# Last output tile: second FFN layer, residual add and store done in two column halves

A Trainium2 kernel in raw Bass, reviewed for correctness before it was run.

## The reference

~~~python
import numpy as np
import jax
import jax.numpy as jnp
def _softmax(x, axis=-1):
    return jax.nn.softmax(x, axis=axis)
def _gelu(x):
    return jax.nn.gelu(x, approximate=True)
def _silu(x):
    return jax.nn.silu(x)
def _sigmoid(x):
    return jax.nn.sigmoid(x)
def _layernorm(x, axis=-1, eps=1e-05):
    m = jnp.mean(x, axis=axis, keepdims=True)
    v = jnp.var(x, axis=axis, keepdims=True)
    return (x - m) / jnp.sqrt(v + eps)
def _scatter_add(tgt, idx, src, axis=0):
    return tgt.at[idx].add(src)
def _segment_sum(src, seg, n):
    return jax.ops.segment_sum(src, seg, n)
kernel_name = 'mk_xattn_ffn_d1_seqx_r2_3bedf5'
def setup_inputs(seed: int=0):
    np.random.seed(seed)
    _w = jnp.asarray
    def _rec_inputs():
        import jax
        import jax.numpy as jnp
        _rk = jax.random.key(seed)
        x = -0.0005207 + 1.001 * jax.random.normal(jax.random.fold_in(_rk, 1), (4, 2048, 512), jnp.float32)
        _lenS = 2048 - jax.random.randint(jax.random.fold_in(_rk, 7), (4,), 0, max(1, 2048 // 4) + 1, jnp.int32)
        _lenS2 = 154 - jax.random.randint(jax.random.fold_in(_rk, 8), (4,), 0, max(1, 154 // 4) + 1, jnp.int32)
        _ctx_1024P = jax.random.normal(jax.random.fold_in(_rk, 11), (4, 16, 512), jnp.float32)
        _ctx_1024c = jax.random.dirichlet(jax.random.fold_in(_rk, 511), 0.3 * jnp.ones((16,), jnp.float32), (4, 154))
        _ctx_1024t = jnp.einsum('bsk,bkd->bsd', _ctx_1024c, _ctx_1024P)
        _ctx_1024t = _ctx_1024t * jax.lax.rsqrt(jnp.mean(jnp.square(_ctx_1024t)) + 1e-12) * 0.953939
        ctx_1024 = -5.72187e-05 + 0.999849 * (_ctx_1024t + 0.3 * jax.random.normal(jax.random.fold_in(_rk, 611), (4, 154, 512), jnp.float32))
        return (x, ctx_1024)
    x, ctx_1024 = _rec_inputs()
    def _L0_xattn_setup():
        import jax, jax.numpy as jnp
        import numpy as np
        key = jax.random.key(seed)
        ks = jax.random.split(key, 5)
        b, n_q, n_kv = (16, 128, 2048)
        query_dim, context_dim, heads, dim_head = (512, 512, 16, 64)
        inner = heads * dim_head
        x = jax.random.normal(ks[0], (b, n_q, query_dim), dtype=jnp.float32)
        context = jax.random.normal(ks[1], (b, n_kv, context_dim), dtype=jnp.float32)
        Wq = jax.random.normal(ks[2], (query_dim, inner), dtype=jnp.float32) * query_dim ** (-0.5)
        Wkv = jax.random.normal(ks[3], (context_dim, 2 * inner), dtype=jnp.float32) * context_dim ** (-0.5)
        Wout = jax.random.normal(ks[4], (inner, query_dim), dtype=jnp.float32) * inner ** (-0.5)
        bout = jnp.zeros((query_dim,), dtype=jnp.float32)
        return {'x': x, 'context': context, 'Wq': Wq, 'Wkv': Wkv, 'Wout': Wout, 'bout': bout}
    _L0_xattn_all = _L0_xattn_setup()
    _L0_xattn_in = {k: v for k, v in _L0_xattn_all.items() if k in ('Wq', 'Wkv', 'Wout', 'bout')}
    del _L0_xattn_all
    def _L0_ffn_setup():
        import jax, jax.numpy as jnp
        import numpy as np
        EPS = 1e-05
        def act_quant(x):
            scale = 127.0 / jnp.clip(jnp.max(jnp.abs(x), axis=-1, keepdims=True), EPS, None)
            xq = jnp.clip(jnp.round(x * scale), -128.0, 127.0)
            return (xq, scale)
        def weight_quant(w):
            scale = 1.0 / jnp.clip(jnp.mean(jnp.abs(w)), EPS, None)
            wq = jnp.clip(jnp.round(w * scale), -1.0, 1.0)
            return (wq, scale)
        def qlinear(x, w, b):
            xq, sx = act_quant(x)
            wq, sw = weight_quant(w)
            y = jnp.einsum('bsd,hd->bsh', xq, wq) / (sx * sw)
            return y + b
        def layernorm(x, gamma, beta):
            mu = jnp.mean(x, axis=-1, keepdims=True)
            var = jnp.mean(jnp.square(x - mu), axis=-1, keepdims=True)
            return (x - mu) * jax.lax.rsqrt(var + EPS) * gamma + beta
        key = jax.random.key(seed)
        ks = jax.random.split(key, 6)
        dim, hidden = (512, 2048)
        B, S = (4, 1024)
        x = jax.random.normal(ks[0], (B, S, dim), dtype=jnp.float32)
        w1 = jax.random.normal(ks[1], (hidden, dim), dtype=jnp.float32) * (1.0 / np.sqrt(dim))
        b1 = jnp.zeros((hidden,), dtype=jnp.float32)
        w2 = jax.random.normal(ks[2], (dim, hidden), dtype=jnp.float32) * (1.0 / np.sqrt(hidden))
        b2 = jnp.zeros((dim,), dtype=jnp.float32)
        gamma = jnp.ones((dim,), dtype=jnp.float32)
        beta = jnp.zeros((dim,), dtype=jnp.float32)
        return {'x': x, 'w1': w1, 'b1': b1, 'w2': w2, 'b2': b2, 'gamma': gamma, 'beta': beta}
    _L0_ffn_all = _L0_ffn_setup()
    _L0_ffn_in = {k: v for k, v in _L0_ffn_all.items() if k in ('w1', 'b1', 'w2', 'b2', 'gamma', 'beta')}
    del _L0_ffn_all
    return {'x': x, 'ctx_1024': ctx_1024, 'L0_xattn_Wq': _L0_xattn_in['Wq'], 'L0_xattn_Wkv': _L0_xattn_in['Wkv'], 'L0_xattn_Wout': _L0_xattn_in['Wout'], 'L0_xattn_bout': _L0_xattn_in['bout'], 'L0_ffn_w1': _L0_ffn_in['w1'], 'L0_ffn_b1': _L0_ffn_in['b1'], 'L0_ffn_w2': _L0_ffn_in['w2'], 'L0_ffn_b2': _L0_ffn_in['b2'], 'L0_ffn_gamma': _L0_ffn_in['gamma'], 'L0_ffn_beta': _L0_ffn_in['beta']}
def reference(x, ctx_1024, L0_xattn_Wq, L0_xattn_Wkv, L0_xattn_Wout, L0_xattn_bout, L0_ffn_w1, L0_ffn_b1, L0_ffn_w2, L0_ffn_b2, L0_ffn_gamma, L0_ffn_beta):
    import jax
    import jax.numpy as jnp
    def _L0_xattn_ref(x, context, Wq, Wkv, Wout, bout):
        import jax, jax.numpy as jnp
        import numpy as np
        heads, dim_head = (16, 64)
        b, n_q, _ = x.shape
        n_kv = context.shape[1]
        scale = dim_head ** (-0.5)
        q = x @ Wq
        kv = context @ Wkv
        k, v = jnp.split(kv, 2, axis=-1)
        def split_heads(t):
            bb, n, _ = t.shape
            return t.reshape(bb, n, heads, dim_head).transpose(0, 2, 1, 3)
        q, k, v = map(split_heads, (q, k, v))
        i_idx = jnp.arange(n_q)[:, None]
        j_idx = jnp.arange(n_kv)[None, :]
        mask = j_idx % n_q == i_idx
        sim = jnp.einsum('bhid,bhjd->bhij', q, k) * scale
        max_neg = -jnp.finfo(sim.dtype).max
        sim = jnp.where(mask[None, None, :, :], sim, max_neg)
        attn = jax.nn.softmax(sim, axis=-1)
        out = jnp.einsum('bhij,bhjd->bhid', attn, v)
        out = out.transpose(0, 2, 1, 3).reshape(b, n_q, heads * dim_head)
        return out @ Wout + bout
    def _L0_ffn_ref(x, w1, b1, w2, b2, gamma, beta):
        import jax, jax.numpy as jnp
        import numpy as np
        EPS = 1e-05
        def act_quant(x):
            scale = 127.0 / jnp.clip(jnp.max(jnp.abs(x), axis=-1, keepdims=True), EPS, None)
            xq = jnp.clip(jnp.round(x * scale), -128.0, 127.0)
            return (xq, scale)
        def weight_quant(w):
            scale = 1.0 / jnp.clip(jnp.mean(jnp.abs(w)), EPS, None)
            wq = jnp.clip(jnp.round(w * scale), -1.0, 1.0)
            return (wq, scale)
        def qlinear(x, w, b):
            xq, sx = act_quant(x)
            wq, sw = weight_quant(w)
            y = jnp.einsum('bsd,hd->bsh', xq, wq) / (sx * sw)
            return y + b
        def layernorm(x, gamma, beta):
            mu = jnp.mean(x, axis=-1, keepdims=True)
            var = jnp.mean(jnp.square(x - mu), axis=-1, keepdims=True)
            return (x - mu) * jax.lax.rsqrt(var + EPS) * gamma + beta
        h = layernorm(x, gamma, beta)
        h = qlinear(h, w1, b1)
        h = jax.nn.gelu(h, approximate=False)
        out = qlinear(h, w2, b2)
        return out
    x = x + _L0_xattn_ref(_layernorm(x, axis=-1), ctx_1024, L0_xattn_Wq, L0_xattn_Wkv, L0_xattn_Wout, L0_xattn_bout)
    x = x + _L0_ffn_ref(_layernorm(x, axis=-1), L0_ffn_w1, L0_ffn_b1, L0_ffn_w2, L0_ffn_b2, L0_ffn_gamma, L0_ffn_beta)
    return x
_drawn_inputs = setup_inputs
def setup_inputs(seed=0):
    import zlib
    import numpy as np
    out = dict(_drawn_inputs(seed))
    spreads = {'L0_xattn_bout': (0.0, 0.1),
     'L0_ffn_b1': (0.0, 0.1),
     'L0_ffn_b2': (0.0, 0.1),
     'L0_ffn_gamma': (1.0, 0.2),
     'L0_ffn_beta': (0.0, 0.307)}
    factors = {}
    for name, (base, spread) in spreads.items():
        noise = np.random.default_rng([zlib.crc32(name.encode()), seed]).standard_normal(out[name].shape)
        drawn = base * np.exp(spread * noise) if base else spread * noise
        out[name] = jnp.asarray(drawn.astype(out[name].dtype))
    for name, factor in factors.items():
        out[name] = (out[name] * factor).astype(out[name].dtype)
    return out
~~~

## The kernel before

This version passed the check below.

Parts that the change does not touch are left out, as marked.

~~~python
import concourse.bass as bass
from concourse import mybir
from contextlib import ExitStack
FP32 = mybir.dt.float32
BF16 = mybir.dt.bfloat16
I16 = mybir.dt.int16
I8 = mybir.dt.int8
ALU = mybir.AluOpType
ACT = mybir.ActivationFunctionType
AX = mybir.AxisListType
P = 128
B, S, D = 4, 2048, 512
HID = 2048
KV = 154
INNER = 1024
T = B * S // P
KD, KI = D // P, INNER // P
HALF = HID // 2
TAIL = KV - P
NT = B * TAIL
NB = NT + B
WELEMS = HID * D
XS = 16
XC = D + P
NJ = HID // (2 * P)
LAG = 3
EPS = 1e-5
QMAX = 127.0
def block_program(nc, x, ctxm_d, ctxt_d, wvT, wout_d, bout, w1T, b1, w2T, b2, gamma, beta, ctx_b0, out, tail_rows, b1_pieces):
    es = ExitStack()
    with es:
        def sb(name, shape, dt=FP32):
            return es.enter_context(nc.sbuf_tensor(name, shape, dt))
        def ps(name, shape, dt=FP32):
            return es.enter_context(nc.psum_tensor(name, shape, dt))
        def sem(name):
            return es.enter_context(nc.semaphore(name))
        w1q = sb("w1q", [P, KD, HID], BF16)
        w2q = sb("w2q", [P, 2 * NJ, D], BF16)
        gamma_b = sb("gamma_b", [P, D])
        beta_b = sb("beta_b", [P, D])
# ... lines 42 to 44 left out
        attn = sb("attn", [P, 3 * B, D])
        xr = sb("xr", [P, XS, D])
        hx = sb("hx", [P, 3, 2, D])
        xq = sb("xq", [P, 2, 2, XC], BF16)
# ... lines 49 to 51 left out
        hT8 = sb("hT8", [P, 2, HID], I8)
        hqT = sb("hqT", [P, 2, NJ, 2, P], BF16)
        stat6 = sb("stat6", [P, 8, 6])
        mv = sb("mv", [P, 8, 2])
# ... lines 56 to 64 left out
        hscale = sb("hscale", [P, 8])
        hdeq = sb("hdeq", [P, 8])
        neg_half = sb("neg_half", [P, 2])
        raw1 = sb("raw1", [P, KD, HID])
# ... lines 69 to 81 left out
        product = [hx[:, 2, 1, :], hx[:, 0, 0, :], hx[:, 0, 1, :]]
        mean_part = xr[:, 14, :]
        ones = hT_words[:, 0:P]
        tail_out = wout[0:NB, 6, :]
# ... lines 86 to 89 left out
        wv = hid[:, :, 0:HID].rearrange("p a (m n) -> p a m n", n=D)
        w2raw = [xr[:, 12:14, :], hq8[:, :, :].rearrange("p a n -> p (a n)").bitcast(FP32).rearrange("p (e n) -> p e n", e=2)]
        hqT_words = [hqT[:, a, :, :, :].rearrange("p j e t -> p (j e t)").bitcast(FP32).rearrange("p (e n) -> p e n", e=2)
                     for a in range(2)]
        w2raw += [hqT_words[0], xr[:, 14:16, :], hqT_words[1]] + [wout[:, 2 * a:2 * a + 2, :] for a in range(3)]
        p1 = ps("p1", [P, HID])
        py = ps("py", [P, 2, D])
        pab = ps("pab", [P, HALF])
        pa, pb = pab[:, 0:D], pab[:, D:HALF]
# ... lines 99 to 112 left out
        tail_done, tail_copied, tail_stored = sem("tail_done"), sem("tail_copied"), sem("tail_stored")
        mean_done, mean_copied = sem("mean_done"), sem("mean_copied")
        attn_done, attn_copied = sem("attn_done"), sem("attn_copied")
        attn_spread = [sem(f"attn_spread{b}") for b in range(B)]
        wabs_dve, wround_dve = sem("wabs_dve"), sem("wround_dve")
        wabs_act = [sem(f"wabs_act{j}") for j in range(2)]
        wsum_done = [sem(f"wsum_done{j}") for j in range(2)]
        wtotal_done = [sem(f"wtotal_done{j}") for j in range(2)]
        wmean_done = [sem(f"wmean_done{j}") for j in range(2)]
        wscale_done = [sem(f"wscale_done{j}") for j in range(2)]
        wround_act = [sem(f"wround_act{j}") for j in range(2)]
        wq_ready = [sem(f"wq_ready{j}") for j in range(2)]
        x_loaded = [sem(f"x_loaded{r}") for r in range(XS)]
        y_stored = [sem(f"y_stored{r}") for r in range(XS)]
        x1_ready, xb_ready = sem("x1_ready"), sem("xb_ready")
        bn_done, stats_ready = sem("bn_done"), sem("stats_ready")
        var_e_done, rstd_ready = sem("var_e_done"), sem("rstd_ready")
        xgamma_done, xstd_done, xnormed = sem("xgamma_done"), sem("xstd_done"), sem("xnormed")
        xmax_done, xstep_done, xscale_ready = sem("xmax_done"), sem("xstep_done"), sem("xscale_ready")
        xdeq_ready, rrows_ready = sem("xdeq_ready"), sem("rrows_ready")
        rr_done = [sem(f"rr_done{a}") for a in range(3)]
        xround_done, xq_ready = sem("xround_done"), sem("xq_ready")
        xT_landed = [sem(f"xT_landed{i}") for i in range(4)]
        ffn1_done, gelu_done = sem("ffn1_done"), sem("gelu_done")
        hmax_half, hmax_done = sem("hmax_half"), sem("hmax_done")
        hstep_done, hscale_ready, hdeq_ready = sem("hstep_done"), sem("hscale_ready"), sem("hdeq_ready")
        hround_done = sem("hround_done")
        hT_landed = [sem(f"hT_landed{i}") for i in range(4)]
        hcast_dve, hcast_act = sem("hcast_dve"), sem("hcast_act")
        ffn2_done, y_ready = sem("ffn2_done"), sem("y_ready")
        row_banks = [pa, pb, pa, py[:, 1, :]]
        def hidden_pair(t, h):
            return [p1[:, 0:HALF], p1[:, HALF:HID], pab[:, :]][(2 * (t - 6) + h if t >= 6 else h) % 3]
        def hidden_bank(t, g):
            return hidden_pair(t, g // 2)[:, (g % 2) * D:(g % 2 + 1) * D]
        def live(t):
            return 0 <= t < T
        def col(t_, t, n=1):
            return t_[:, t % 8:t % 8 + n]
        def xtile(t, n=1):
            return xr[:, t % XS:t % XS + n, :]
        def htile(t, n=1):
            return hx[:, (t // 2) % 3, t % 2:t % 2 + n, :]
        def w_raw(j, n):
            return raw1[:, :, n * D:(n + 1) * D] if j == 0 else w2raw[n]
        def w_q(j, n):
            return w1q[:, :, n * D:(n + 1) * D] if j == 0 else w2q[:, 2 * n:2 * n + 2, :]
        block = es.enter_context(nc.Block())
        @block.sync
        def _(sp):
            def load_x(t):
                if t >= XS:
                    sp.wait_ge(y_stored[t % XS], 16 * (t // XS))
                elif t >= 12:
                    sp.wait_ge(wround_act[1], 1 if t < 14 else 4)
                sp.dma_start(xr[:, t % XS, :], x[t * P:(t + 1) * P, :]).then_inc(x_loaded[t % XS], 16)
            def load_wv(m):
                sp.dma_start(wv[:, m // 4, m % 4, :], wvT[m * P:(m + 1) * P, :]).then_inc(chunk_loaded[m], 16)
            def load_w1(i):
                k, h = i // 2, i % 2
                sp.dma_start(raw1[:, k, h * HALF:(h + 1) * HALF], w1T[k * P:(k + 1) * P, h * HALF:(h + 1) * HALF])\
                    .then_inc(w1_loaded[i], 16)
            def load_w2(j):
                if j == 3:
                    sp.wait_ge(mean_done, 1)
                if j == 5:
                    sp.wait_ge(wvo_done, KD)
                sp.dma_start(w2raw[j], w2T[j * 2 * P:(j + 1) * 2 * P, :].rearrange("(p e) n -> p e n", e=2))\
                    .then_inc(w2_loaded[j], 16)
            def load_ctx_b0():
                sp.dma_start(ctx_rows, ctx_b0[0:P, :]).then_inc(ctx_b0_loaded, 16)
                sp.dma_start(ctx_end, ctx_b0[P:KV, :]).then_inc(ctx_b0_loaded, 16)
            def load_ctx():
                sp.dma_start(ctxt[:, :, 0:NT], ctxt_d.rearrange("(k p) n -> p k n", p=P)).then_inc(ctxt_loaded, 16)
                for k in range(KD):
                    sp.dma_start(ctxm[k], ctxm_d[k * P:(k + 1) * P, :]).then_inc(ctxm_loaded, 16)
            def load_b1():
                sp.dma_start(b1f, b1.rearrange("(p n) -> p n", n=P)).then_inc(b1_loaded, 16)
            def store_b1():
                sp.wait_ge(b1_split, 5)
                sp.dma_start(b1_pieces.rearrange("b a (p n) -> p (b a) n", n=P), b1p.rearrange("p b a n -> p (b a) n")).then_inc(b1_stored, 16)
            def load_b1_rows():
                sp.wait_ge(const_set, 4)
                sp.wait_ge(b1_stored, 16)
                for g in range(4):
                    sp.dma_start(b1rows[32 * g:32 * g + 12, :], b1_pieces.rearrange("b a n -> (b a) n")[:, g * D:(g + 1) * D])\
                        .then_inc(b1_rows, 16)
            def store(t):
                sp.wait_ge(y_ready, t + 1)
                sp.dma_start(out[t * P:(t + 1) * P, :], xr[:, t % XS, :]).then_inc(y_stored[t % XS], 16)
            def spread_tail(b):
                mean = tail_rows[NT + b, :]
                sp.dma_start(attn[0:TAIL, 3 * b + 1, :], tail_rows[b * TAIL:(b + 1) * TAIL, :])\
                    .then_inc(attn_spread[b], 16)
                sp.dma_start(attn[TAIL:P, 3 * b + 1, :], mean.partition_broadcast(P - TAIL))\
                    .then_inc(attn_spread[b], 16)
                if b:
                    sp.dma_start(attn[:, 3 * b + 2, :], mean.partition_broadcast(P)).then_inc(attn_spread[b], 16)
            def transpose_x(t):
                u = t // 2
                sp.wait_ge(xq_ready, t + 1)
                sp.wait_ge(rrows_ready, t + 1)
                if u >= 2:
                    sp.wait_ge(ffn1_done, 2 * (2 * (u - 2) + 2))
                sp.dma_start_transpose(xqT[:, u % 2, t % 2, :, :], xq[:, u % 2, t % 2, :])\
                    .then_inc(xT_landed[t % 4], 16)
            def transpose_h(t):
                sp.wait_ge(hround_done, t + 1)
                if t >= 2:
                    sp.wait_ge(hcast_dve, t - 1)
                    sp.wait_ge(hcast_act, t - 1)
                sp.dma_start_transpose(hT8[:, t % 2, :].bitcast(I16).rearrange("p (j n) -> p j n", j=NJ),
                                       hq8[:, t % 2, :].bitcast(I16)).then_inc(hT_landed[t % 4], 16)
            load_ctx_b0()
            load_b1()
            sp.dma_start(gamma_b[:, :], gamma.partition_broadcast(P)).then_inc(gamma_loaded, 16)
            load_wv(0)
            load_wv(1)
            load_wv(2)
# ... lines 232 to 279 left out
            load_x(14)
            transpose_h(1)
            load_x(15)
            transpose_h(2)
            sp.wait_ge(tail_copied, 1)
            sp.dma_start(tail_rows, tail_out).then_inc(tail_stored, 16)
            store(0)
            transpose_x(6)
            transpose_x(7)
            transpose_h(3)
            load_x(16)
            transpose_h(4)
            sp.wait_ge(tail_stored, 16)
            sp.wait_ge(attn_copied, B)
            spread_tail(1)
            store(1)
            for s in range(6, T + LAG + 2):
                if s % 2 == 1:
                    for t in (s + 1, s + 2):
                        if live(t):
                            transpose_x(t)
                if live(s - LAG - 1):
                    store(s - LAG - 1)
                if live(s - 1):
                    transpose_h(s - 1)
                if live(s + 11):
                    load_x(s + 11)
                if s in (6, 7, 8):
                    spread_tail((s - 4) % B)
            for r in range(XS):
                sp.wait_ge(y_stored[r], 16 * (T // XS))
        @block.gpsimd
        def _(pool):
            pool.memset(ones[:, :], 1.0).then_inc(const_set, 1)
            pool.memset(neg_half[:, :], -0.5).then_inc(const_set, 1)
            pool.memset(rr[:, :, :, :], 0.0).then_inc(const_set, 1)
            pool.memset(b1rows[:, :], 0.0).then_inc(const_set, 1)
            def top(v):
                return v.bitcast(BF16).rearrange("p (n two) -> p n two", two=2)[:, :, 1]
            def split_b1():
                pool.wait_ge(b1_loaded, 16)
                pool.tensor_copy(b1p[:, 0, :, :], top(b1f).unsqueeze(1).broadcast_to([16, 4, P])).then_inc(b1_split, 1)
                pool.tensor_tensor(b1res[:, 0, :], b1f, top(b1f), ALU.subtract).then_inc(b1_split, 1)
                pool.wait_ge(b1_split, 2)
                pool.tensor_copy(b1p[:, 1, :, :], top(b1res[:, 0, :]).unsqueeze(1).broadcast_to([16, 4, P])).then_inc(b1_split, 1)
                pool.tensor_tensor(b1res[:, 1, :], b1res[:, 0, :], top(b1res[:, 0, :]), ALU.subtract).then_inc(b1_split, 1)
                pool.wait_ge(b1_split, 4)
                pool.tensor_copy(b1p[:, 2, :, :], top(b1res[:, 1, :]).unsqueeze(1).broadcast_to([16, 4, P])).then_inc(b1_split, 1)
            def add_attention(t, n):
                r, b = (t + 2) % 16, (t + 2) // 16 % B
                for i in range(n):
                    pool.wait_ge(x_loaded[(t + i) % XS], 16 * (t // XS + 1))
                if r < 2:
                    pool.wait_ge(attn_copied, (4, 1, 2, 3)[b])
                    pool.wait_ge(attn_spread[b], 48 if b else 32)
                    a = attn[:, 3 * b + r:3 * b + r + n, :]
                elif n == 2:
                    a = attn[:, 3 * b + 2:3 * b + 3, :].broadcast_to([P, 2, D])
                else:
                    a = attn[:, 3 * b + 2:3 * b + 3, :]
                pool.tensor_tensor(xtile(t, n), xtile(t, n), a, ALU.add).then_inc(x1_ready, n)
            def inverse_std(t, n):
                pool.wait_ge(stats_ready, t + n)
                pool.tensor_scalar(col(var_e, t, n), mv[:, t % 8:t % 8 + n, 1], 1.0 + EPS, EPS * EPS,
                                   ALU.mult, ALU.add).then_inc(var_e_done, n)
                pool.wait_ge(var_e_done, t + n)
                pool.tensor_tensor(col(rstd, t, n), col(var_e, t, n), neg_half[:, 0:n], ALU.pow)\
                    .then_inc(rstd_ready, n)
            def add_beta(t, n):
                pool.wait_ge(xstd_done, t + n)
                bb = beta_b[:, :].unsqueeze(1)
                if n == 2:
                    bb = bb.broadcast_to([P, 2, D])
                pool.tensor_tensor(htile(t, n), htile(t, n), bb, ALU.add).then_inc(xnormed, n)
            def add_b2(t):
                pool.wait_ge(xgamma_done, t + 1)
                pool.tensor_tensor(xtile(t), xtile(t), b2_b[:, :, :], ALU.add).then_inc(xb_ready, 1)
            def scale_rows(t, n):
                u, i = t // 2, t % 2
                pool.wait_ge(xscale_ready, t + n)
                pool.tensor_tensor(col(xdeq, t, n), col(xstep, t, n), wmean[:, 0:1].broadcast_to([P, n]), ALU.mult)\
                    .then_inc(xdeq_ready, n)
                q = rr[:, u % 2, i:i + n, :]
                hi = q.bitcast(BF16).rearrange("p i (a two) -> p i a two", two=2)[:, :, :, 1]
                pool.tensor_tensor(q[:, :, 0], col(xscale, t, n), wscale[:, 0:1].broadcast_to([P, n]), ALU.mult)\
                    .then_inc(rr_done[0], n)
                pool.wait_ge(rr_done[0], t + n)
# ... lines 367 to 380 left out
            def hidden_deq(t):
                pool.wait_ge(hstep_done, t + 1)
                pool.tensor_tensor(col(hdeq, t), col(hstep, t), wmean[:, 1:2], ALU.mult).then_inc(hdeq_ready, 1)
            split_b1()
            pool.wait_ge(mean_copied, 1)
# ... lines 386 to 443 left out
            for s in range(6, T + LAG):
                if live(s - 2):
                    hidden_deq(s - 2)
                if s % 2 == 0:
# ... lines 448 to 454 left out
                    if live(s + 2):
                        widen_x(s + 2, 2)
                else:
                    if live(s + 7):
                        add_attention(s + 7, 1)
# ... lines 460 to 464 left out
        def _(act):
# ... lines 466 to 490 left out
            def times_std(t):
                act.wait_ge(rstd_ready, t + 1)
                act.wait_ge(xgamma_done, t + 1)
                nc.scalar.activation(htile(t), htile(t), ACT.Copy, scale=col(rstd, t)).then_inc(xstd_done, 1)
            def round_x(t):
                act.wait_ge(xscale_ready, t + 1)
                if t >= 4:
                    act.wait_ge(xT_landed[t % 4], 16 * (t // 4))
                nc.scalar.activation(xq[:, (t // 2) % 2, t % 2, 0:D].bitcast(I16), htile(t)[:, 0, :], ACT.Copy,
                                     scale=col(xscale, t)).then_inc(xround_done, 1)
            def gelu(t, h):
                if h == 0:
# ... lines 503 to 506 left out
                nc.scalar.activation(hid[:, t % 2, h * HALF:(h + 1) * HALF], hidden_pair(t, h), ACT.Gelu,
                                     scale=col(xdeq, t)).then_inc(gelu_done, 1)
            def round_h(t):
                act.wait_ge(hscale_ready, t + 1)
                if t >= 2:
                    act.wait_ge(hT_landed[(t - 2) % 4], 16 * ((t - 2) // 4 + 1))
                else:
                    act.wait_ge(wround_act[1], 2)
                nc.scalar.activation(hq8[:, t % 2, :], hid[:, t % 2, 0:HID], ACT.Copy, scale=col(hscale, t))\
                    .then_inc(hround_done, 1)
            def widen_h(t):
                act.wait_ge(hT_landed[t % 4], 16 * (t // 4 + 1))
                if t >= 2:
                    act.wait_ge(ffn2_done, t - 1)
                else:
                    act.wait_ge(wround_act[1], 2 * t + 3)
# ... lines 523 to 603 left out
            for s in range(6, T + LAG):
# ... lines 605 to 612 left out
                if s % 2 == 0:
                    for t in (s + 2, s + 3):
                        if live(t):
                            round_x(t)
                else:
                    for t in (s + 5, s + 6):
                        if live(t):
                            times_std(t)
        @block.vector
        def _(dve):
            def copy_ctx_mean():
                dve.wait_ge(ctx_mean_done, 1)
                nc.vector.tensor_scalar(ctx_mean, py[:, 0, :], 1.0 / KV, None, ALU.mult).then_inc(ctx_mean_copied, 1)
            def mean_product(m):
                dve.wait_ge(chunk_loaded[m], 32)
                dve.wait_ge(ctx_mean_copied, 1)
                if m >= 3:
                    dve.wait_ge(vmean_done, m - 1)
                nc.vector.tensor_tensor(product[m % 3], wv[:, m // 4, m % 4, :], ctx_mean, ALU.mult).then_inc(vprod_dve, 1)
            def mean_weighted(m):
                dve.wait_ge(chunk_loaded[m], 32)
                dve.wait_ge(vmean_done, m + 2)
                if m == 0:
                    nc.vector.tensor_scalar(mean_part, wout[:, m, :], vmean[:, m:m + 1], None, ALU.mult)\
                        .then_inc(mean_part_done, 1)
                else:
                    dve.wait_ge(mean_part_done, m)
                    nc.vector.scalar_tensor_tensor(mean_part, wout[:, m, :], vmean[:, m:m + 1], mean_part,
                                                   ALU.mult, ALU.add).then_inc(mean_part_done, 1)
            def mean_row():
                dve.wait_ge(bout_loaded, 16)
                dve.wait_ge(mean_done, 1)
                nc.vector.tensor_tensor(attn[:, 2, :], py[:, 1, :], bout_b[:, :], ALU.add).then_inc(mean_copied, 1)
            def ctx_sum(k):
                dve.wait_ge(ctxm_loaded, 16 * KD)
                nc.vector.tensor_reduce(cmain[:, k, :], ctxm[k].rearrange("p (b n) -> p b n", b=B),
                                        AX.X, ALU.add).then_inc(csum_done, 1)
            def ctx_means():
                dve.wait_ge(ctxt_loaded, 16)
                nc.vector.tensor_reduce(ctail[:, :, :], ctxt[:, :, 0:NT].rearrange("p k (b n) -> p k b n", b=B),
                                        AX.X, ALU.add).then_inc(csum_done, 1)
                dve.wait_ge(csum_done, KD + 1)
                nc.vector.tensor_tensor(cmain[:, :, :], cmain[:, :, :], ctail[:, :, :], ALU.add).then_inc(csum_done, 1)
                dve.wait_ge(csum_done, KD + 2)
                nc.vector.tensor_scalar(ctxt[:, :, NT:NB], cmain[:, :, :], 1.0 / KV, None, ALU.mult)\
                    .then_inc(cmean_done, 1)
            def tail_rows_out():
                dve.wait_ge(tail_done, 1)
                nc.vector.tensor_tensor(tail_out, py[0:NB, 0, :], bout_b[0:NB, :], ALU.add).then_inc(tail_copied, 1)
            def abs_w1(i):
                k, h = i // 2, i % 2
                dve.wait_ge(w1_loaded[i], 16)
                nc.vector.tensor_reduce(wpart[:, 0, i:i + 1], raw1[:, k, h * HALF:(h + 1) * HALF], AX.X, ALU.add,
                                        apply_absolute_value=True).then_inc(wabs_dve, 1)
            def weight_sum(j):
                if j == 0:
                    dve.wait_ge(wabs_dve, 2)
                dve.wait_ge(wabs_act[j], (6, 8)[j])
                nc.vector.tensor_reduce(wsum[:, j:j + 1], wpart[:, j, :], AX.X, ALU.add).then_inc(wsum_done[j], 1)
            def weight_scale(j):
                dve.wait_ge(wtotal_done[j], 1)
                nc.vector.tensor_scalar(wmean[:, j:j + 1], py[:, 1, j:j + 1], 1.0 / WELEMS, EPS,
                                        ALU.mult, ALU.max).then_inc(wmean_done[j], 1)
                dve.wait_ge(wmean_done[j], 1)
                nc.vector.reciprocal(wscale[:, j:j + 1], wmean[:, j:j + 1]).then_inc(wscale_done[j], 1)
            def round_w1(n):
                dve.wait_ge(wscale_done[0], 1)
                nc.vector.tensor_scalar(w_q(0, n).bitcast(I16), w_raw(0, n), wscale[:, 0:1], None,
                                        ALU.mult).then_inc(wround_dve, 1)
            def clip(j, n):
                if j == 1:
                    dve.wait_ge(wround_act[1], n + 1)
                elif n % 2:
                    dve.wait_ge(wround_act[0], n // 2 + 1)
                else:
                    dve.wait_ge(wround_dve, n // 2 + 1)
                nc.vector.tensor_scalar(w_q(j, n), w_q(j, n).bitcast(I16), -1.0, 1.0, ALU.max, ALU.min)\
                    .then_inc(wq_ready[j], 1)
            def statistics(t):
                dve.wait_ge(x1_ready, t + 1)
                nc.vector.bn_stats(stat6[:, t % 8, :], xtile(t)[:, 0, :]).then_inc(bn_done, 1)
                dve.wait_ge(bn_done, t + 1)
                nc.vector.bn_aggr(mv[:, t % 8, :], stat6[:, t % 8, :]).then_inc(stats_ready, 1)
            def centre(t):
                dve.wait_ge(stats_ready, t + 1)
                if t >= 6:
                    dve.wait_ge(xround_done, t - 5)
                nc.vector.scalar_tensor_tensor(htile(t)[:, 0, :], xtile(t)[:, 0, :], mv[:, t % 8, 0:1], gamma_b[:, :],
                                               ALU.subtract, ALU.mult).then_inc(xgamma_done, 1)
            def x_scale(t, n):
                dve.wait_ge(xnormed, t + n)
                nc.vector.tensor_reduce(col(xmax, t, n), htile(t, n), AX.X, ALU.max,
                                        apply_absolute_value=True).then_inc(xmax_done, n)
                dve.wait_ge(xmax_done, t + n)
                for i in range(t, t + n):
                    nc.vector.tensor_scalar(col(xstep, i), col(xmax, i), EPS, 1.0 / QMAX,
                                            ALU.max, ALU.mult).then_inc(xstep_done, 1)
                dve.wait_ge(xstep_done, t + n)
                nc.vector.reciprocal(col(xscale, t, n), col(xstep, t, n)).then_inc(xscale_ready, n)
            def half_scale(t):
                dve.wait_ge(gelu_done, 2 * t + 1)
                nc.vector.tensor_reduce(hid[:, t % 2, HID:HID + 1], hid[:, t % 2, 0:HALF], AX.X, ALU.max,
                                        apply_absolute_value=True).then_inc(hmax_half, 1)
            def hidden_scale(t):
                dve.wait_ge(hmax_half, t + 1)
                dve.wait_ge(gelu_done, 2 * t + 2)
                nc.vector.tensor_reduce(col(hmax, t), hid[:, t % 2, HALF:HID + 1], AX.X, ALU.max,
                                        apply_absolute_value=True).then_inc(hmax_done, 1)
                dve.wait_ge(hmax_done, t + 1)
                nc.vector.tensor_scalar(col(hstep, t), col(hmax, t), EPS, 1.0 / QMAX,
                                        ALU.max, ALU.mult).then_inc(hstep_done, 1)
                dve.wait_ge(hstep_done, t + 1)
                nc.vector.reciprocal(col(hscale, t), col(hstep, t)).then_inc(hscale_ready, 1)
            def widen_h(t):
                dve.wait_ge(hT_landed[t % 4], 16 * (t // 4 + 1))
                if t >= 2:
                    dve.wait_ge(ffn2_done, t - 1)
                else:
                    dve.wait_ge(wround_act[1], 2 * t + 3)
                nc.vector.tensor_copy(hqT[:, t % 2, 0:NJ // 2, :, :],
                                      hT8[:, t % 2, 0:HALF].rearrange("p (j t e) -> p j e t", e=2, t=P))\
                    .then_inc(hcast_dve, 1)
            def result(t):
                dve.wait_ge(ffn2_done, t + 1)
                dve.wait_ge(hdeq_ready, t + 1)
                if t % 2 == 0:
                    dve.wait_ge(xb_ready, t + 2)
                nc.vector.scalar_tensor_tensor(xtile(t)[:, 0, :], py[:, t % 2, :], col(hdeq, t), xtile(t)[:, 0, :],
                                               ALU.mult, ALU.add).then_inc(y_ready, 1)
            def attn_rows(i):
                dve.wait_ge(attn_done, i + 1)
                nc.vector.tensor_tensor(attn[:, 3 * ((i + 1) % B), :], row_banks[i], bout_b[:, :], ALU.add).then_inc(attn_copied, 1)
            copy_ctx_mean()
            mean_product(0)
            mean_product(1)
            mean_product(2)
            mean_product(3)
            mean_weighted(0)
            mean_weighted(1)
            mean_weighted(2)
            mean_product(4)
            mean_product(5)
            mean_weighted(3)
            mean_product(6)
            mean_product(7)
            mean_weighted(4)
            mean_weighted(5)
            mean_weighted(6)
            mean_weighted(7)
            mean_row()
            abs_w1(0)
            statistics(0)
            dve.wait_ge(gamma_loaded, 16)
            centre(0)
            statistics(1)
            statistics(2)
            statistics(3)
            abs_w1(4)
# ... lines 771 to 841 left out
            for s in range(6, T + LAG + 1):
# ... lines 843 to 855 left out
                if live(s):
                    half_scale(s)
                    hidden_scale(s)
        @block.tensor
        def _(pe):
            def warm_up():
                pe.wait_ge(const_set, 1)
                for _ in range(8):
                    nc.tensor.matmul(pa[:, 0:P], ones[:, :], ones[:, :], start=True, stop=True)
            def context_mean():
                pe.wait_ge(const_set, 3)
                pe.wait_ge(ctx_b0_loaded, 32)
                nc.tensor.matmul(py[:, 0, :], ones[:, :], ctx_rows, start=True, stop=False)
                nc.tensor.matmul(py[:, 0, :], ones[0:TAIL, :], ctx_end, start=False, stop=True).then_inc(ctx_mean_done, 1)
            def products(first, last):
                for i in range(first, last):
                    m, k = (i // 2, i % 2) if i < 2 * KI else (i % KI, i // KI)
                    if i < 2 * KI and k == 0:
                        pe.wait_ge(chunk_loaded[m], 32)
                    mm = nc.tensor.matmul(p1[:, k * D:(k + 1) * D], wv[:, m // 4, m % 4, k * P:(k + 1) * P],
                                          wout[:, m, :], start=(m == 0), stop=(m == KI - 1))
                    if m == KI - 1:
                        mm.then_inc(wvo_done, 1)
            def mean_row():
                pe.wait_ge(mean_part_done, KI)
                nc.tensor.matmul(py[:, 1, :], ones[:, :], mean_part, start=True, stop=True).then_inc(mean_done, 1)
            def weight_total(j):
                pe.wait_ge(mean_copied, 1)
                pe.wait_ge(wsum_done[j], 1)
                nc.tensor.matmul(py[:, 1, j:j + 1], ones[:, :], wsum[:, j:j + 1], start=True, stop=True)\
                    .then_inc(wtotal_done[j], 1)
            def out_rows(i):
# ... lines 888 to 894 left out
                for k in range(KD):
                    mm = nc.tensor.matmul(row_banks[i], ctxm[k][:, b * P:(b + 1) * P], wvo[:, k, :],
                                          start=(k == 0), stop=(k == KD - 1))
                mm.then_inc(attn_done, 1)
            def tail_product():
                pe.wait_ge(cmean_done, 1)
                pe.wait_ge(wvo_copied, KD)
                for k in range(KD):
                    mm = nc.tensor.matmul(py[0:NB, 0, :], ctxt[:, k, :], wvo[:, k, :], start=(k == 0), stop=(k == KD - 1))
                mm.then_inc(tail_done, 1)
            def bias(t):
                pe.wait_ge(xT_landed[t % 4], 16 * (t // 4 + 1))
                if t == 0:
                    pe.wait_ge(b1_rows, 64)
                    pe.wait_ge(wvo_copied, KD)
                else:
                    pe.wait_ge(gelu_done, 2 * t - (1 if t > 6 else 0))
                xT = xqT[:, (t // 2) % 2, t % 2, :, :]
                for g in range(4):
                    nc.tensor.matmul(hidden_bank(t, g), xT[32 * g:32 * g + 32, KD, :],
                                     b1rows[32 * g:32 * g + 32, :], start=True, stop=False,
                                     tile_position=(32 * g, 0))
            def first_layer(t, h):
                xT = xqT[:, (t // 2) % 2, t % 2, :, :]
                for n in (2 * h, 2 * h + 1):
                    if t == 0:
                        pe.wait_ge(wq_ready[0], n + 1)
                    for k in range(KD):
                        mm = nc.tensor.matmul(hidden_bank(t, n), xT[:, k, :], w1q[:, k, n * D:(n + 1) * D],
                                              start=False, stop=(k == KD - 1))
                mm.then_inc(ffn1_done, 1)
            def second_layer(t, first=0, last=2 * NJ):
                pe.wait_ge(hcast_dve, t + 1)
                pe.wait_ge(hcast_act, t + 1)
                if t == 0:
                    pe.wait_ge(tail_copied, 1)
                    pe.wait_ge(wq_ready[1], last // 2)
                elif t == 1:
                    pe.wait_ge(attn_copied, B)
                else:
                    pe.wait_ge(y_ready, t - 1)
                for c in range(first, last):
                    mm = nc.tensor.matmul(py[:, t % 2, :], hqT[:, t % 2, c // 2, c % 2, :], w2q[:, c, :],
                                          start=(c == 0), stop=(c == 2 * NJ - 1))
                if last == 2 * NJ:
                    mm.then_inc(ffn2_done, 1)
            warm_up()
            context_mean()
            products(0, 14)
            mean_row()
            products(14, 30)
            weight_total(0)
            products(30, 32)
            out_rows(0)
            bias(0)
            out_rows(1)
            out_rows(2)
            first_layer(0, 0)
            first_layer(0, 1)
            weight_total(1)
            bias(1)
            first_layer(1, 0)
            first_layer(1, 1)
            out_rows(3)
            bias(2)
            first_layer(2, 0)
            first_layer(2, 1)
            tail_product()
            bias(3)
            first_layer(3, 0)
            first_layer(3, 1)
            bias(4)
            first_layer(4, 0)
            first_layer(4, 1)
            second_layer(0, 0, NJ)
            second_layer(0, NJ)
            second_layer(1)
            bias(5)
# ... lines 973 to 982 left out
def kernel(x, ctx_1024, L0_xattn_Wq, L0_xattn_Wkv, L0_xattn_Wout, L0_xattn_bout,
# ... lines 984 to 1005 left out
    args = {n: nc.dram_tensor(n, a.shape, mybir.dt.from_np(a.dtype), kind="ExternalInput").ap()
            for n, a in arrays.items()}
    out = nc.dram_tensor("out", (B * S, D), FP32, kind="ExternalOutput").ap()
    tail_rows = nc.dram_tensor("tail_rows", (NB, D), FP32, kind="Internal").ap()
    b1_pieces = nc.dram_tensor("b1_pieces", (3, 4, HID), BF16, kind="Internal").ap()
    block_program(nc, out=out, tail_rows=tail_rows, b1_pieces=b1_pieces, **args)
    r = run_bass_kernel_spmd(nc, [arrays], core_ids=[0])
    return np.roll(np.asarray(r.results[0]["out"]), 2 * P, axis=0).reshape(B, S, D)
~~~

## The change

The end of the kernel is a serial chain for tile T - 1: sixteen accumulating matmuls, a scaled residual add on the Vector engine, then the store. The change splits that tile into two halves of 256 columns. TensorE finishes the left half first and signals `last_half`, so the Vector engine can add it and SP can store it while TensorE computes the right half. New semaphores `last_half` and `y_half` carry the left half, `ffn2_done` and `y_ready` keep their counts through the right half, and the final wait on `y_stored` allows for the extra store.

~~~diff
--- before.py
+++ after.py
@@ -139,8 +139,9 @@
         hround_done = sem("hround_done")
         hT_landed = [sem(f"hT_landed{i}") for i in range(4)]
         hcast_dve, hcast_act = sem("hcast_dve"), sem("hcast_act")
         ffn2_done, y_ready = sem("ffn2_done"), sem("y_ready")
+        last_half, y_half = sem("last_half"), sem("y_half")
         row_banks = [pa, pb, pa, py[:, 1, :]]
         def hidden_pair(t, h):
             return [p1[:, 0:HALF], p1[:, HALF:HID], pab[:, :]][(2 * (t - 6) + h if t >= 6 else h) % 3]
         def hidden_bank(t, g):
@@ -197,8 +198,14 @@
                 for g in range(4):
                     sp.dma_start(b1rows[32 * g:32 * g + 12, :], b1_pieces.rearrange("b a n -> (b a) n")[:, g * D:(g + 1) * D])\
                         .then_inc(b1_rows, 16)
             def store(t):
+                if t == T - 1:
+                    sp.wait_ge(y_half, 1)
+                    sp.dma_start(out[t * P:(t + 1) * P, 0:D // 2], xr[:, t % XS, 0:D // 2]).then_inc(y_stored[t % XS], 16)
+                    sp.wait_ge(y_ready, t + 1)
+                    sp.dma_start(out[t * P:(t + 1) * P, D // 2:D], xr[:, t % XS, D // 2:D]).then_inc(y_stored[t % XS], 16)
+                    return
                 sp.wait_ge(y_ready, t + 1)
                 sp.dma_start(out[t * P:(t + 1) * P, :], xr[:, t % XS, :]).then_inc(y_stored[t % XS], 16)
             def spread_tail(b):
                 mean = tail_rows[NT + b, :]
@@ -306,9 +313,9 @@
                     load_x(s + 11)
                 if s in (6, 7, 8):
                     spread_tail((s - 4) % B)
             for r in range(XS):
-                sp.wait_ge(y_stored[r], 16 * (T // XS))
+                sp.wait_ge(y_stored[r], 16 * (T // XS) + (16 if r == (T - 1) % XS else 0))
         @block.gpsimd
         def _(pool):
             pool.memset(ones[:, :], 1.0).then_inc(const_set, 1)
             pool.memset(neg_half[:, :], -0.5).then_inc(const_set, 1)
@@ -732,12 +739,20 @@
                 nc.vector.tensor_copy(hqT[:, t % 2, 0:NJ // 2, :, :],
                                       hT8[:, t % 2, 0:HALF].rearrange("p (j t e) -> p j e t", e=2, t=P))\
                     .then_inc(hcast_dve, 1)
             def result(t):
+                dve.wait_ge(hdeq_ready, t + 1)
+                if t == T - 1:
+                    dve.wait_ge(last_half, 1)
+                    nc.vector.scalar_tensor_tensor(xtile(t)[:, 0, 0:D // 2], py[:, t % 2, 0:D // 2], col(hdeq, t), xtile(t)[:, 0, 0:D // 2],
+                                                   ALU.mult, ALU.add).then_inc(y_half, 1)
                 dve.wait_ge(ffn2_done, t + 1)
-                dve.wait_ge(hdeq_ready, t + 1)
                 if t % 2 == 0:
                     dve.wait_ge(xb_ready, t + 2)
+                if t == T - 1:
+                    nc.vector.scalar_tensor_tensor(xtile(t)[:, 0, D // 2:D], py[:, t % 2, D // 2:D], col(hdeq, t), xtile(t)[:, 0, D // 2:D],
+                                                   ALU.mult, ALU.add).then_inc(y_ready, 1)
+                    return
                 nc.vector.scalar_tensor_tensor(xtile(t)[:, 0, :], py[:, t % 2, :], col(hdeq, t), xtile(t)[:, 0, :],
                                                ALU.mult, ALU.add).then_inc(y_ready, 1)
             def attn_rows(i):
                 dve.wait_ge(attn_done, i + 1)
@@ -932,8 +947,16 @@
                 elif t == 1:
                     pe.wait_ge(attn_copied, B)
                 else:
                     pe.wait_ge(y_ready, t - 1)
+                if t == T - 1:
+                    for half, done in ((0, last_half), (1, ffn2_done)):
+                        cols = slice(half * D // 2, (half + 1) * D // 2)
+                        for c in range(2 * NJ):
+                            mm = nc.tensor.matmul(py[:, t % 2, cols], hqT[:, t % 2, c // 2, c % 2, :], w2q[:, c, cols],
+                                                  start=(c == 0), stop=(c == 2 * NJ - 1))
+                        mm.then_inc(done, 1)
+                    return
                 for c in range(first, last):
                     mm = nc.tensor.matmul(py[:, t % 2, :], hqT[:, t % 2, c // 2, c % 2, :], w2q[:, c, :],
                                           start=(c == 0), stop=(c == 2 * NJ - 1))
                 if last == 2 * NJ:
~~~

## The check

The check is the build for the chip, then a run in the instruction-level simulator with its race detector on. The run must end, and the outputs must be finite and agree with the reference within bounds. The ways it can end:

A. it passes
B. a data race: two accesses to the same memory (SBUF, PSUM or DRAM) that nothing orders, a PSUM bank conflict among them
C. a semaphore race: a wait that different increments can meet, or an increment or clear that is not ordered with a wait and can change what the wait sees
D. deadlock or hang: instructions wait on each other for ever, whether the build finds the cycle, the simulator stops, or the run times out
E. NaN or inf turns up in an output or on the way
F. wrong values: finite, but they differ from the reference by more than the check allows
G. a read of memory that was never written or still holds another tile's data, or an access out of bounds
H. the build refuses the kernel: no space, an operand or instruction that the hardware rules do not allow, or a check of the builder such as low-precision accumulation
I. the chip stops the program with an error

## The review, before the run

Numbers first: T = 64, so the changed tile is t = 63. Its parity is 1, its x slot is 15, and its accumulator is `py[:, 1, :]`.

**PSUM, the riskiest place.** `p1` takes four banks, `py` two and `pab` two, which is all eight. `py[:, 1, :]` is 512 fp32, exactly one 2 KiB bank, so both column halves lie in the same bank and in all four quadrants.

- TensorE runs sixteen matmuls into columns 0:256, and the last one increments `last_half`. It goes straight on to sixteen matmuls into columns 256:512, with no wait between the groups.
- The Vector engine passes `dve.wait_ge(last_half, 1)` and reads `py[:, t % 2, 0:D // 2]`.
- Nothing orders that read against the second group. `y_half` is awaited only by SP, and the last Vector progress TensorE waited for is `pe.wait_ge(y_ready, t - 1)`, which concerns tile 61.

The overlap is not marginal. Sixteen matmuls of 256 columns take about 16 × 109 ns = 1.7 µs warm. The read takes roughly (120 + 256)/0.96 = 390 ns and is released just as the second group starts.

Disjoint columns do not help. The Trainium skill's page "PSUM — Partial Sum Buffer" says two engines on one bank and quadrant at once collide even at different addresses, and that the reader can get wrong data.

The rest of the visible kernel keeps whole banks apart. `second_layer` alternates `py[:, t % 2, :]`, `hidden_pair` rotates pairs of whole banks, and `row_banks` are whole banks. `weight_total(1)` shares a bank with the read in `weight_scale(0)`, but `first_layer(0, …)` waits on `wq_ready[0]`, which comes after that read. This change brings in the first visible unordered access pair inside a bank.

**Written bits.** The right half's `start=(c == 0)` clears the bits of the whole bank, the left half's included. The left group is already complete, and clearing leaves its data alone, so the sums stay correct. Splitting columns leaves each column's K order unchanged.

**Semaphore counts.**
- `ffn2_done` still rises once per tile. `last_half` and `y_half` rise once, provided the elided main loop calls `second_layer` once for tile 63. The visible split calls are only for tile 0.
- `y_ready` still reaches 64, through the right half.
- `y_stored[15]` gets 16 each from tiles 15, 31 and 47, and 32 from tile 63: 80 in all. The final wait is 16·4 + 16 = 80, and no wait asks for a value between 48 and 80.

**Deadlock.** Moving `hdeq_ready` ahead of `ffn2_done` only reorders two waits the Vector engine made anyway. Pool's `hidden_deq` depends on earlier Vector work. TensorE does not wait for the left result. No cycle appears.

**SBUF and DRAM.** The left store reads `xr[:, 15, 0:256]` after `y_half`. The right add writes 256:512, which is disjoint, and its store waits for `y_ready` 64. The two `out` ranges are disjoint. For the residual operand, result(62) already waited for `xb_ready` 64. `hqT` has no later writer after tile 63.

**Shapes.** `cols` gives 0:256 and 256:512. Destination, moving operand and Vector operands agree, and N = 256 fits a bank.

**Least trusted place:** the missing wait between the two groups in `second_layer` for `t == T - 1`. Waiting for `y_half` there would be safe but would put the left add back on the critical path. A better repair puts one half in a hidden bank: tile 63's `hcast_*` waits imply every gelu read of those banks has finished.

Chances: A 19%, B 73%, C 2%, D 1%, E 1%, F 2%, G 1%, H 1%, I 0%.

Forecast: B

## The result

The version failed with a data race.

~~~text
PsumBankConflict: PSUM bank conflict (core 0): DVE READ(py) and the earlier PE WRITE(py) both use PSUM bank 5, partitions 0-31, and nothing orders them: the earlier instruction is PE instruction #2385 and engine DVE is only synchronized with PE instructions through #2369. Two engines may not access one 2048-byte PSUM bank within the same 32-partition quadrant at the same time, reads included and whether or not their bytes overlap (here partitions 0-127 on PE and 0-127 on DVE): the bank is one single-ported RAM per partition and the hardware does not arbitrate. On trn2 the NEFF runs to completion and NRT reports TRAINIUM_NC_ERROR_TYPE_PSUM_COLLISION (NRT_EXEC_COMPLETED_WITH_ERR, code 1004), a colliding read can return corrupted data and a colliding Activation or DVE write is mostly dropped; measured for every pairing of a PE write, an Activation read or write and a DVE read or write in one block, clean across quadrants and across banks. Order the two with a semaphore wait, or put them on different banks. (neuron-cc's scheduler fences such pairs, in a pass concourse does not run; Tile serializes the accesses to each PSUM bank.)
Prior Instruction I-7758 :  PE Matmult out=[dt.float32@py_set+768:[[1024, 128], [1, 256]]] in=[dt.bfloat16@w2q_set+7936:[[8192, 128], [1, 256]], dt.bfloat16@hqT_set+3968:[[4096, 128], [1, 128]]] start_tensor_calc=False stop_tensor_calc=True tile_size=(128, 128) tile_position=(0, 0)  update:S[ffn2_done]++1
Current Instruction I-5011 : DVE TensorScalarPtr wait:S[last_half]>=1 out=[dt.float32@xr_set+7680:[[8192, 128], [1, 256]]] in=[dt.float32@py_set+512:[[1024, 128], [1, 256]], dt.float32@hdeq_set+7:[[8, 128], [1, 1]], dt.float32@xr_set+7680:[[8192, 128], [1, 256]]] op0=AluOpType.mult reverse0=False op1=AluOpType.add reverse1=False apply_transpose=False is_tensor_scalar_addr=False is_scalar_tensor_tensor=True is_tensor_tensor_scan=False negate_second_output=False  update:S[y_half]++1
~~~

## The repair

A later version passed the same check. Against the failing version:

~~~diff
--- before.py
+++ after.py
@@ -743,19 +743,19 @@
                 dve.wait_ge(hdeq_ready, t + 1)
                 if t == T - 1:
                     dve.wait_ge(last_half, 1)
                     nc.vector.scalar_tensor_tensor(xtile(t)[:, 0, 0:D // 2], py[:, t % 2, 0:D // 2], col(hdeq, t), xtile(t)[:, 0, 0:D // 2],
                                                    ALU.mult, ALU.add).then_inc(y_half, 1)
                 dve.wait_ge(ffn2_done, t + 1)
                 if t % 2 == 0:
                     dve.wait_ge(xb_ready, t + 2)
                 if t == T - 1:
-                    nc.vector.scalar_tensor_tensor(xtile(t)[:, 0, D // 2:D], py[:, t % 2, D // 2:D], col(hdeq, t), xtile(t)[:, 0, D // 2:D],
+                    nc.vector.scalar_tensor_tensor(xtile(t)[:, 0, D // 2:D], pab[:, 0:D // 2], col(hdeq, t), xtile(t)[:, 0, D // 2:D],
                                                    ALU.mult, ALU.add).then_inc(y_ready, 1)
                     return
                 nc.vector.scalar_tensor_tensor(xtile(t)[:, 0, :], py[:, t % 2, :], col(hdeq, t), xtile(t)[:, 0, :],
                                                ALU.mult, ALU.add).then_inc(y_ready, 1)
             def attn_rows(i):
                 dve.wait_ge(attn_done, i + 1)
                 nc.vector.tensor_tensor(attn[:, 3 * ((i + 1) % B), :], row_banks[i], bout_b[:, :], ALU.add).then_inc(attn_copied, 1)
             copy_ctx_mean()
             mean_product(0)
@@ -943,22 +943,23 @@
                 pe.wait_ge(hcast_act, t + 1)
                 if t == 0:
                     pe.wait_ge(tail_copied, 1)
                     pe.wait_ge(wq_ready[1], last // 2)
                 elif t == 1:
                     pe.wait_ge(attn_copied, B)
                 else:
                     pe.wait_ge(y_ready, t - 1)
                 if t == T - 1:
-                    for half, done in ((0, last_half), (1, ffn2_done)):
+                    pe.wait_ge(gelu_done, 2 * T)
+                    for half, bank, done in ((0, py[:, t % 2, 0:D // 2], last_half), (1, pab[:, 0:D // 2], ffn2_done)):
                         cols = slice(half * D // 2, (half + 1) * D // 2)
                         for c in range(2 * NJ):
-                            mm = nc.tensor.matmul(py[:, t % 2, cols], hqT[:, t % 2, c // 2, c % 2, :], w2q[:, c, cols],
+                            mm = nc.tensor.matmul(bank, hqT[:, t % 2, c // 2, c % 2, :], w2q[:, c, cols],
                                                   start=(c == 0), stop=(c == 2 * NJ - 1))
                         mm.then_inc(done, 1)
                     return
                 for c in range(first, last):
                     mm = nc.tensor.matmul(py[:, t % 2, :], hqT[:, t % 2, c // 2, c % 2, :], w2q[:, c, :],
                                           start=(c == 0), stop=(c == 2 * NJ - 1))
                 if last == 2 * NJ:
                     mm.then_inc(ffn2_done, 1)
             warm_up()
~~~

## Which parts matter

Each of these was run through the same check:

- only the part of the repair at lines 752 to 752 (from `nc.vector.scalar_tensor_tensor(xtile(t)[:, 0, D // 2:D], py[:, t % 2, `) of the failing version: failed with a data race, as before
- only the part of the repair at lines 952 to 955 (from `for half, done in ((0, last_half), (1, ffn2_done)):`) of the failing version: gave wrong values ("output 0 (4, 2048, 512): relative error 1.021e-01 (under 2e-2 is asked for); farthest at (0, 231, 328): -5.886763572692871 for 1.1000292301177979")

## Why

The fault is that TensorE may still be writing a PSUM bank while the Vector engine reads it. In the new branch of `second_layer`, both halves go to `py[:, t % 2, cols]`. At t = T - 1 = 63 the parity is 1, so both halves are columns of `py[:, 1, :]`: 512 fp32, one whole 2048-byte bank. `p1` fills four banks and `py` comes next, so this is bank 5, the one the message names.

The order of events:

1. TensorE issues 2·NJ = 16 matmuls into columns 0:256, and the last increments `last_half`.
2. With no wait between, the loop issues sixteen more into columns 256:512, and the last increments `ffn2_done`.
3. The Vector engine passes `dve.wait_ge(last_half, 1)` and reads `py[:, t % 2, 0:D // 2]`.

Step 3 is ordered after the first group. Nothing orders it against the second, because `y_half` is awaited only by SP.

The message fits number for number. The Vector read is at `py_set+512`, the left half. The TensorE write is at `py_set+768`, the right half, and carries `ffn2_done`. TensorE instruction #2385 against "only synchronized with PE instructions through #2369" is a gap of 16, the length of the second group. The two byte ranges are disjoint, and the message says that does not matter.

The repair sends the right half to `pab[:, 0:D // 2]`. `pab` follows `py`, so its first half is bank 6. While the Vector engine reads bank 5, TensorE writes bank 6, and the right half is read only after `ffn2_done`. The access pair no longer exists, so this cures the fault and does not merely silence the check.

The runs of parts separate the two edits.

- The Vector edit alone still races. TensorE keeps writing the right half into bank 5 beside the left read.
- The TensorE edit alone reports no race but gives wrong values. The right half is now in `pab`, while the Vector engine still adds `py[:, 1, 256:512]`. By the code those columns were last filled for tile 61, and the left group's `start` does not change their data.

The reported element agrees. The output is rolled by 256 rows, so row 231 of batch 0 is row 8192 - 25 = 8167 of `out`. That is row 103 of tile 63, and column 328 lies in the right half. The TensorE edit therefore removes the race, and the Vector edit makes the reader follow the data. Both are needed.

The added `pe.wait_ge(gelu_done, 2 * T)` orders the write to `pab` after ScalarE's reads of it. By `hidden_pair`, tile 63 uses the two halves of `p1`, since 114 % 3 = 0 and 115 % 3 = 1. Tile 62's second half is the last in `pab`, since 113 % 3 = 2.

The wait may be redundant. `hcast_dve` at 64 already needs `hT_landed`, which needs `hround_done` at 64, then `hscale_ready` at 64, and that needs `gelu_done` at 128. The repair without this wait was not run, so the evidence does not settle whether it is needed.

The semaphores `last_half` and `y_half`, the split store, the 80 expected on `y_stored[15]` and the earlier `hdeq_ready` wait are unchanged in the passing version, so none of them is the fault by itself. Keeping one bank and making TensorE wait for `y_half` between the halves should also order the pair, at the cost of the overlap; not run.

## On a chip

Yes, it can do harm: the Trainium skill's page "PSUM — Partial Sum Buffer" reports that a TensorE write and a VectorE read on one bank and quadrant at once raise `PSUM_COLLISION` with status 1004, disjoint columns included, and that the read mostly returns wrong data. By the engine pages' timings the second group lasts about 1.7 µs and the read about 0.4 µs, and the read can be released near the group's start, so an overlap is likely. No chip run is shown.

## The review in hindsight

The review chose the right letter and the right place. The deciding step was to turn columns into banks before looking at semaphores: "`py[:, 1, :]` is 512 fp32, exactly one 2 KiB bank, so both column halves lie in the same bank". It then looked for a wait between the two groups, found that "`y_half` is awaited only by SP", and refused to let disjoint columns close the question. The message repeats that pair of accesses.

Its suggested repair, one half in a hidden bank, is the one that passed. The passing version adds an explicit `gelu_done` wait where the review relied on the `hcast_*` chain; no run separates the two.

One sentence deserves a closer look. It calls `y_ready` at t - 1 the last Vector progress that TensorE waited for, "which concerns tile 61". That wait is last in the code, and `pe.wait_ge(hcast_dve, t + 1)` above it covers Vector work on tile 63. The conclusion stands, because the left read of tile 63 comes after that work too and is ordered by neither wait.

## What to carry to other kernels

When a PSUM result is split so that one part is consumed while the next is computed, count banks and quadrants rather than columns: halves of one 2048-byte bank in the same 32-partition quadrants need a wait between reader and writer, or separate banks. A semaphore on the first group orders the reader after that group, not against the next one, so look for what holds back the next group. When an accumulator moves to another bank, move its reader in the same edit and order the first write after that bank's earlier readers; here, moving the writer alone exchanged the race for stale values.
